# A change to a kernel

A Trainium2 kernel in raw Bass. Each change is traced through the code before it is run; then its result is given, and at the end why.

## The inputs

From the reference program:

~~~python
kernel_name = 'mk_adaln_ffn_d1_seqx_r2_4e7306'
~~~

The reference program's inputs, by name, type and shape:

~~~text
x: float32 [16, 512, 1024]
cond_1024: float32 [16, 512]
L0_cond_W3: float32 [512, 1024]
L0_cond_b3: float32 [1024]
L0_cond_W2: float32 [1024, 1024]
L0_cond_b2: float32 [1024]
L0_ffn_W_base: float32 [1024, 1024]
L0_ffn_b_base: float32 [1024]
L0_ffn_A_s: float32 [1024, 16]
L0_ffn_B_s: float32 [16, 1024]
L0_ffn_A_r: float32 [6, 1024, 16]
L0_ffn_B_r: float32 [6, 16, 1024]
L0_ffn_W_router: float32 [1024, 6]
L0_ffn_b_router: float32 [6]
~~~

## The kernel

This version passes the check below. Parts that the changes do not touch are left out, as marked.

~~~python
from contextlib import ExitStack
import concourse.bass as bass
from concourse import mybir
F32 = mybir.dt.float32
F32R = mybir.dt.float32r
ALU = mybir.AluOpType
ACT = mybir.ActivationFunctionType
AX = mybir.AxisListType
P = 128
NPROD = 7
H = 4
G11, G22, G12, G21 = range(4)
ONTO = (2, 3, 4, 6)
BATCH_OF = {G11: 0, G21: 0, G12: 1, G22: 1}
HALF_OF = {G11: 0, G21: 1, G12: 0, G22: 1}
C11, C12, C22, C21 = range(4)
GB, GA = range(2)
Q11, Q12, Q21, Q22 = range(4)
def adaln_ffn(nc, xT, condT, w3, w2, b2, wbase, bbase, acat, bcat, brouter, outT, E, R):
    NB, K, _, T = xT.shape
    NP = NB // 2
    D = K * P
    QK = w3.shape[1]
    AC = P
    assert E + (E + 1) * R <= AC
    TT = T // P
    HALF = K // 2
    OPS = NPROD * H
    LAST = NP - 1
    ALL = 2 * NP
    y_dram = nc.dram_tensor("y_scratch", (NB, K, P, T), F32, kind="Internal").ap()
    hw_dram = nc.dram_tensor("hw_scratch", (NB, AC, T), F32, kind="Internal").ap()
    logits_dram = nc.dram_tensor("logits_scratch", (NB, E, T), F32, kind="Internal").ap()
    gates_dram = nc.dram_tensor("gates_scratch", (NB, E, T), F32, kind="Internal").ap()
    with ExitStack() as ctx:
        def sb(name, shape, dt=F32, stack=ctx):
            return stack.enter_context(nc.sbuf_tensor(name, shape, dt))
        def sem(name):
            return ctx.enter_context(nc.semaphore(name))
# ... lines 40 to 96 left out
        earlier = sb("earlier", [P, E, E], F32, stage1)
# ... lines 98 to 108 left out
        stage2 = ExitStack()
        sb("pad5", [P, D], F32, stage2)
        low_raw = sb("low_raw", [AC, D], F32, stage2)
        sb("pad6", [P, T], F32, stage2)
        ha_raw = sb("ha_raw", [AC, T], F32, stage2)
        hb_raw = sb("hb_raw", [AC, T], F32, stage2)
        stage2.close()
        low_hi = sb("low_hi", [AC, D], F32R)
        low_lo = sb("low_lo", [AC, D], F32R)
        ha_hi = sb("ha_hi", [AC, T], F32R)
        ha_lo = sb("ha_lo", [AC, T], F32R)
        hb_lo = sb("hb_lo", [AC, T], F32R)
        hb_hi = sb("hb_hi", [AC, T], F32R)
        hd = sb("hd", [AC, T])
        ps = ctx.enter_context(nc.psum_tensor("ps", [P, 8, T], F32))
        Z_BANK = 4
        H_BANK = {GA: 6, GB: 7}
        Q_BANK, QT_BANK, WARM_BANK = 4, 6, 0
        q_tok = [ps[:, QT_BANK + h, 0:HALF * NB].rearrange("p (m b) -> p m b", b=NB) for h in range(2)]
        warm_set = sem("warm_set")
        cond_loaded = sem("cond_loaded")
        bias_loaded = sem("bias_loaded")
        w3_loaded = [sem(f"w3_loaded{n}") for n in range(2 * QK)]
        w2_loaded = [sem(f"w2_loaded{n}") for n in range(3 * H)]
        q_sum = sem("q_sum")
        q_copied = sem("q_copied")
        q_turned = sem("q_turned")
        q_biased = sem("q_biased")
        q_ready = sem("q_ready")
        first_hi_done = sem("first_hi_done")
        w2_hi_done = sem("w2_hi_done")
        s4_hi_done = sem("s4_hi_done")
        s3_hi_done = sem("s3_hi_done")
        a22_hi_done = sem("a22_hi_done")
        w2_lo_done = sem("w2_lo_done")
        s2_hi_done = sem("s2_hi_done")
        s1_hi_done = sem("s1_hi_done")
        s1_made = sem("s1_made")
        s2_made = sem("s2_made")
        s4_made = sem("s4_made")
        s3_made = sem("s3_made")
        const_step = sem("const_step")
        grow_set = sem("grow_set")
        x_loaded = [sem(f"x_loaded{t}") for t in range(4 * H)]
        first_sum = sem("first_sum")
        first_mean = sem("first_mean")
        first_x1 = sem("first_x1")
        x_scaled = {q: sem(f"x_scaled{q}") for q in (G11, G22, G21)}
        shift_made = [sem(f"shift_made{q}") for q in ("a1", "b2", "t1", "a2")]
        shift2_made = sem("shift2_made")
        t1_made = sem("t1_made")
        t2_made = sem("t2_made")
        t3_made = sem("t3_made")
        t4_made = sem("t4_made")
        hi_done = sem("hi_done")
        lo_done = sem("lo_done")
        op_used = sem("op_used")
        bank_done = sem("bank_done")
        p0_copied = sem("p0_copied")
        u2_copied = sem("u2_copied")
        u4_copied = sem("u4_copied")
        c11_done = sem("c11_done")
        relu_done = sem("relu_done")
        c12_done = sem("c12_done")
        c22_done = sem("c22_done")
        c21_done = sem("c21_done")
        buf1_stored = [sem(f"buf1_stored{j}") for j in range(H)]
        buf2_stored = [sem(f"buf2_stored{j}") for j in range(H)]
        buf3_stored = [sem(f"buf3_stored{j}") for j in range(H)]
        a_loaded = sem("a_loaded")
        a_hi_made = sem("a_hi_made")
        a_made = sem("a_made")
        yhi_done = sem("yhi_done")
        ylo_done = sem("ylo_done")
        y_used = sem("y_used")
        h_copied = sem("h_copied")
        logits_stored = sem("logits_stored")
        logits_loaded = sem("logits_loaded")
        gate_step = sem("gate_step")
        shift_ready = sem("shift_ready")
        exp_done = sem("exp_done")
        gates_ready = sem("gates_ready")
        gates_stored = sem("gates_stored")
        grow_loaded = sem("grow_loaded")
        hw_ready = sem("hw_ready")
        hw_stored = [sem("hwb_stored"), sem("hwa_stored")]
        wl_loaded = [sem(f"wl_loaded{n}") for n in range(NPROD)]
        wh_loaded = [sem(f"wh_loaded{n}") for n in range(NPROD)]
        wb_s1 = sem("wb_s1")
        wb_s2 = sem("wb_s2")
        wb_s4 = sem("wb_s4")
        wb_s3 = sem("wb_s3")
        wb_hi_done = sem("wb_hi_done")
        wb_lo_done = sem("wb_lo_done")
        low_loaded = sem("low_loaded")
        low_hi_done = sem("low_hi_done")
        low_done = sem("low_done")
        ha_loaded = sem("ha_loaded")
        hb_loaded = sem("hb_loaded")
        hd_loaded = sem("hd_loaded")
        hd_made = sem("hd_made")
        lr_hi_done = sem("lr_hi_done")
        lr_lo_done = sem("lr_lo_done")
        lr_done = sem("lr_done")
        c11_low = sem("c11_low")
        c11_out = sem("c11_out")
        x12_loaded = [sem(f"x12_loaded{j}") for j in range(H)]
        x22_added = sem("x22_added")
        x21_added = sem("x21_added")
        last_half_stored = sem("last_half_stored")
        def slot(g, n, k):
            return H * ((g + n) % 2) + k
        def op_no(g, n, k):
            return OPS * g + H * n + k + 1
        def used_no(g, n, k):
            return (H - 1) * (NPROD * g + n) + k + 1
        def group_no(g, n, j):
            return OPS * g + H * n + j + 1
        def four(g, j):
            return H * g + j + 1
        def scaled_no(i, q, k):
            return H * (i - (q == G11)) + k + 1
        def y_no(i, c, j):
            return 4 * H * i + H * c + j + 1
        def gate_no(i, w):
            return 2 * i + w + 1
        def loads(g, q, n=0):
            if g < NP:
                return 16 * (g + 1)
            return 16 * (NP + {G11: 1, G21: 1, G12: 3, G22: 2}[q] * (g - NP) + n + 1)
        tile = lambda q, k: H * q + k
        STEPS = 10
        WB_ORDER = (0, 1, 3, 2, 4, 5, 6)
        wb_no = lambda n, k: H * WB_ORDER.index(n) + k + 1
        block = ctx.enter_context(nc.Block())
        @block.sync
        def _(sp):
            def load_x(i, q, k):
                sp.dma_start(src[:, tile(q, k), :], xT[2 * i + BATCH_OF[q], H * HALF_OF[q] + k]
                             ).then_inc(x_loaded[tile(q, k)], 16)
            def load_y(p, q, k):
                if q == G11:
                    sp.wait_ge(buf1_stored[k], 16 * (2 * p + 1))
                elif q == G12:
                    sp.wait_ge(buf1_stored[k], 16 * (2 * p + 2))
                elif q == G22:
                    sp.wait_ge(buf3_stored[k], 16 * (p + 1))
                else:
                    sp.wait_ge(buf2_stored[k], 16 * (p + 1))
                sp.dma_start(src[:, tile(q, k), :], y_dram[2 * p + BATCH_OF[q], H * HALF_OF[q] + k]
                             ).then_inc(x_loaded[tile(q, k)], 16)
            def load_next(i, q, k):
                if i < LAST:
                    load_x(i + 1, q, k)
                else:
                    load_y(0, q, k)
            def load_w3(h, k):
                sp.dma_start(w3_raw[:, h, k], w3[h, k]).then_inc(w3_loaded[h * QK + k], 16)
            def load_w2(q, raw, k):
                sp.dma_start(raw[:, k, :], w2[q // 2, H * (q % 2) + k]).then_inc(w2_loaded[H * min(q, Q21) + k], 16)
            def load_quadrant(out, q, done):
                first = K * (q // 2) + H * (q % 2)
                sp.dma_start(out, wbase[first:first + H].rearrange("k p w -> p k w")).then_inc(done, 16)
            def store_logits(i, w):
                sp.wait_ge(h_copied, gate_no(i, w))
                sp.dma_start(logits_dram[2 * i + (w == GB)], h_sb[w][0:E, :]).then_inc(logits_stored, 16)
            def load_logits(i, w):
                n = gate_no(i, w)
                sp.wait_ge(logits_stored, 16 * n)
                if n > 1:
                    sp.wait_ge(exp_done, n - 1)
                sp.dma_start(logits[:], logits_dram[2 * i + (w == GB)].rearrange("e (p t) -> p e t", t=TT)
                             ).then_inc(logits_loaded, 16)
            def store_gates(i, w):
                sp.wait_ge(gates_ready, gate_no(i, w))
                sp.dma_start(gates_dram[2 * i + (w == GB)].rearrange("e (p t) -> p e t", t=TT), wtok[:]
                             ).then_inc(gates_stored, 16)
            def load_grow(i, w):
                n = gate_no(i, w)
                sp.wait_ge(gates_stored, 16 * n)
                if n > 1:
                    sp.wait_ge(hw_ready, n - 1)
                else:
                    sp.wait_ge(grow_set, 2)
                for e in range(E):
                    sp.dma_start(grow[E + e * R:E + (e + 1) * R, :],
                                 gates_dram[2 * i + (w == GB), e].partition_broadcast(R)).then_inc(grow_loaded, 16)
            def store_hw(i, w):
                sp.wait_ge(hw_ready, gate_no(i, w))
                sp.dma_start(hw_dram[2 * i + (w == GB)], h_sb[w][:]).then_inc(hw_stored[w], 16)
            load_w3(0, 0)
            load_w3(0, 2)
            load_w3(1, 0)
            load_x(0, G11, 0)
            load_w3(1, 2)
            for k in range(1, H):
                load_x(0, G11, k)
                load_w2(Q11, r11, k)
            for k in range(H):
                load_x(0, G21, k)
                load_w2(Q12, r12, k)
            for k in range(H):
                load_x(0, G12, k)
            for k in range(H):
                load_x(0, G22, k)
            for k in range(H):
                load_w2(Q21, r21, k)
                load_w2(Q22, r22, k)
            sp.dma_start(b2_sb[:], b2).then_inc(bias_loaded, 16)
            sp.dma_start(bb_sb[:], bbase).then_inc(bias_loaded, 16)
            sp.dma_start(br_sb[:], brouter.partition_broadcast(P)).then_inc(bias_loaded, 16)
            sp.dma_start(a_raw[:], acat).then_inc(a_loaded, 16)
            def store_c11(i, j):
                sp.wait_ge(relu_done, four(i, j))
                sp.dma_start(y_dram[2 * i, j], buf1[:, j, :]).then_inc(buf1_stored[j], 16)
            def pair(i):
# ... lines 325 to 328 left out
                if last:
                    sp.wait_ge(bank_done, group_no(i, 0, H - 1))
                    load_quadrant(wl_raw[:, 0], Q11, wl_loaded[0])
                for j in range(H if i > 0 else 2):
# ... lines 333 to 347 left out
                if last:
                    sp.wait_ge(bank_done, group_no(i, 2, H - 1))
                    load_quadrant(wl_raw[:, 2], Q21, wl_loaded[2])
                    load_quadrant(wh_raw[:, 2], Q22, wh_loaded[2])
# ... lines 352 to 360 left out
                for k in range(H):
                    sp.wait_ge(lo_done, op_no(i, 5, k))
                    load_next(i, G11, k)
                    if k == 0 and i > 0:
                        load_grow(i - 1, GA)
                    if k > 0:
# ... lines 367 to 374 left out
                for k in range(H):
                    sp.wait_ge(lo_done, op_no(i, 6, k))
                    load_next(i, G21, k)
                    if k == 0 and i > 0:
                        store_hw(i - 1, GA)
                    if k > 0:
# ... lines 381 to 388 left out
                if last:
                    sp.wait_ge(bank_done, group_no(i, 5, H - 1))
                    load_quadrant(wl_raw[:, 5], Q11, wl_loaded[5])
                    load_quadrant(wh_raw[:, 5], Q21, wh_loaded[5])
# ... lines 393 to 397 left out
            def load_ha(p):
                if p == 0:
                    sp.wait_ge(y_used, y_no(LAST, C21, H - 1))
                else:
                    sp.wait_ge(bank_done, group_no(NP + p - 1, 6, H - 1))
                sp.wait_ge(hw_stored[GA], 16 * (p + 1))
                sp.dma_start(ha_raw[:], hw_dram[2 * p]).then_inc(ha_loaded, 16)
            def load_hb(p):
                if p > 0:
                    sp.wait_ge(bank_done, group_no(NP + p - 1, 5, H - 1))
                    sp.wait_ge(hw_stored[GB], 16 * (p + 1))
                else:
                    sp.wait_ge(hw_stored[GB], 16 * NP)
                sp.dma_start(hb_raw[:], hw_dram[2 * p + 1]).then_inc(hb_loaded, 16)
            def load_hd(p):
                if p > 0:
                    sp.wait_ge(lr_lo_done, 3 * p)
                else:
                    sp.wait_ge(c21_done, four(LAST, H - 1))
                sp.dma_start(hd[:], hw_dram[2 * p]).then_inc(hd_loaded, 16)
            def pair2(p):
# ... lines 419 to 434 left out
                for k in range(H):
                    sp.wait_ge(lo_done, op_no(g, 3, k))
                    sp.dma_start(src[:, tile(G12, k), :], xT[2 * p, k]).then_inc(x_loaded[tile(G12, k)], 16)
                    if k == 1 and p == 0:
                        store_gates(LAST, GB)
                if p == 0:
# ... lines 441 to 492 left out
        def _(pool):
# ... lines 494 to 503 left out
            def shift_of(i, q, ks=range(H)):
                for k in ks:
                    if q == G12:
                        pool.wait_ge(t1_made, four(i, k))
                    else:
                        pool.wait_ge(x_scaled[q], scaled_no(i, q, k))
                at = slice(H * q + ks[0], H * q + ks[0] + len(ks))
                nc.gpsimd.tensor_scalar(shift[:, at], vsum[:, at], 1.0 / T, None,
                                        ALU.mult).then_inc(shift_made[q], len(ks))
            def shift2_of(i, ks=range(H)):
                k = ks[-1]
                pool.wait_ge(shift_made[G22], four(i, k))
                pool.wait_ge(shift_made[G12], four(i, k))
                nc.gpsimd.tensor_tensor(shift2[:, ks[0]:k + 1], shift[:, H * G22 + ks[0]:H * G22 + k + 1],
                                        shift[:, H * G12 + ks[0]:H * G12 + k + 1], ALU.subtract
                                        ).then_inc(shift2_made, len(ks))
            def w2_high(n, raw, k):
                nc.gpsimd.tensor_copy(w_hi[:, n, k, :], raw[:, k, :]).then_inc(w2_hi_done, 1)
# ... lines 522 to 538 left out
        def _(act):
            def x_scale(i, q, k):
                t = tile(q, k)
                act.wait_ge(x_loaded[t], 16 * (i + 1))
                if i == 0:
                    act.wait_ge(q_ready, 1 + HALF_OF[q])
                nc.scalar.activation(src[:, t, :], src[:, t, :], ACT.Identity,
                                     scale=qn[:, H * HALF_OF[q] + k, 2 * i + BATCH_OF[q]:2 * i + BATCH_OF[q] + 1],
                                     accum_out=vsum[:, t:t + 1]).then_inc(x_scaled[q], 1)
            def free(g, n, k):
                if k < H - 1:
                    act.wait_ge(op_used, used_no(g, n, k) - 2 * (H - 1))
                else:
                    act.wait_ge(bank_done, group_no(g, n, H - 1) - 2 * H)
            def high(g, n, k, first=False):
                func, source, shifted = ACT.Copy, src, False
                if n == 2:
                    source, t = buf3, k
# ... lines 557 to 565 left out
                elif g < NP:
                    act.wait_ge(shift_made[q], four(g - (n == 0), k))
                    shifted = True
                elif n == 3:
                    act.wait_ge(t1_made, four(g, k))
                else:
                    act.wait_ge(x_loaded[t], loads(g, q))
                    func = ACT.Copy if n == 0 else ACT.Relu
                if not first:
                    free(g, n, k)
                if shifted:
# ... lines 577 to 598 left out
            def copy_p0(g, j):
                act.wait_ge(bank_done, group_no(g, 0, j))
                if g > 0:
                    act.wait_ge(buf1_stored[j], 16 * 2 * g)
                if 0 < g <= NP:
                    act.wait_ge(y_used, y_no(g - 1, C12, j))
                nc.scalar.activation(buf1[:, j, :], ps[:, j, :], ACT.Copy).then_inc(p0_copied, 1)
            def copy_u2(g, j):
                act.wait_ge(bank_done, group_no(g, 2, j))
                if g > 0:
                    act.wait_ge(buf2_stored[j], 16 * g)
                if 0 < g <= NP:
                    act.wait_ge(y_used, y_no(g - 1, C21, j))
                nc.scalar.activation(buf2[:, j, :], ps[:, j, :], ACT.Copy).then_inc(u2_copied, 1)
            def copy_u4(g, j):
                act.wait_ge(bank_done, group_no(g, 3, j))
                if g == 0:
                    nc.scalar.activation(src[:, tile(G12, j), :], ps[:, j, :], ACT.Copy).then_inc(u4_copied, 1)
                    return
                act.wait_ge(t4_made, four(g, j))
                act.wait_ge(t3_made, four(g, j))
                act.wait_ge(lo_done, op_no(g, 2, j))
                nc.scalar.activation(buf3[:, j, :], ps[:, j, :], ACT.Copy).then_inc(u4_copied, 1)
            def relu(i, j):
                act.wait_ge(c11_done, four(i, j))
                nc.scalar.activation(buf1[:, j, :], buf1[:, j, :], ACT.Relu).then_inc(relu_done, 1)
            def c12(i, j):
                act.wait_ge(bank_done, group_no(i, 4, j))
                act.wait_ge(buf1_stored[j], 16 * (2 * i + 1))
                act.wait_ge(y_used, y_no(i, C11, j))
                nc.scalar.activation(buf1[:, j, :], ps[:, j, :], ACT.Relu, bias=b2_sb[:, j:j + 1]
                                     ).then_inc(c12_done, 1)
            def copy_h(i, w):
                act.wait_ge(y_used, y_no(i, C22 if w == GB else C21, H - 1))
                if i > 0:
                    act.wait_ge(hw_stored[w], 16 * i)
                nc.scalar.activation(h_sb[w][:], ps[0:AC, H_BANK[w], :], ACT.Copy).then_inc(h_copied, 1)
            def exponent(i, w):
                act.wait_ge(shift_ready, gate_no(i, w))
                nc.scalar.activation(ex[:], logits[:], ACT.Exp).then_inc(exp_done, 1)
            def first_hi(k):
                act.wait_ge(first_x1, k + 1)
                act.wait_ge(first_mean, k + 1)
                nc.scalar.activation(act_hi[:, slot(0, 0, k), :], src[:, tile(G11, k), :], ACT.Identity,
                                     bias=shift[:, tile(G11, k):tile(G11, k) + 1]).then_inc(hi_done, 1)
            def first_w2(k):
                act.wait_ge(w2_loaded[H * Q11 + k], 16)
                nc.scalar.activation(w_hi[:, 0, k, :], r11[:, k, :], ACT.Copy).then_inc(first_hi_done, 1)
            def first_total(k):
                t = tile(G11, k)
                act.wait_ge(x_loaded[t], 16)
                nc.scalar.activation(act_lo[:, slot(0, 1, k), :], src[:, t, :], ACT.Copy,
                                     accum_out=vsum[:, t:t + 1]).then_inc(first_sum, 1)
# ... lines 652 to 662 left out
            act.wait_ge(q_sum, 2)
            nc.scalar.activation(qrow[:, D // 2:D], ps[0:NB, Q_BANK + 1, :], ACT.Copy).then_inc(q_copied, 1)
            first_total(2)
            first_hi(1)
# ... lines 667 to 672 left out
            for k in range(1, H):
                x_scale(0, G21, k)
                high(0, 1, k - 1, True)
            high(0, 1, H - 1, True)
            for k in range(H):
                x_scale(0, G22, k)
            for j in range(H):
                copy_p0(0, j)
            def sum_high(n, raw, k):
                act.wait_ge(s2_made if n == 2 else s1_made, k + 1)
                nc.scalar.activation(w_hi[:, n, k, :], raw[:, k, :], ACT.Copy
                                     ).then_inc(s2_hi_done if n == 2 else s1_hi_done, 1)
# ... lines 685 to 693 left out
            def wb_high(n, k):
                if n == 3:
                    act.wait_ge(bank_done, group_no(LAST, 3, H - 1))
                    act.wait_ge(wb_s1, k + 1)
                elif n == 2:
# ... lines 699 to 707 left out
            def s3_high(k):
                act.wait_ge(s3_made, k + 1)
                nc.scalar.activation(w_hi[:, 5, k, :], r21[:, k, :], ACT.Copy).then_inc(s3_hi_done, 1)
            def pair(i):
# ... lines 712 to 773 left out
                else:
# ... lines 775 to 801 left out
                    for j in range(H):
# ... lines 803 to 805 left out
                        if j in (1, 2):
                            y_high(i, C11, j + 1)
                        if not last:
                            x_scale(i + 1, G22, j)
                    y_high(i, C12, 0)
                    c12(i, H - 1)
                    y_high(i, C12, 1)
                    for j in range(H):
                        high(i, 6, j)
                        if j >= 2:
                            y_high(i, C12, j)
                        if not last:
                            x_scale(i + 1, G11, j)
                        else:
                            wb_high(3, j)
                    y_high(i, C22, 0)
                    for j in range(H):
                        high(i + 1, 0, j)
                        if j > 0:
                            y_high(i, C22, j)
                        if not last:
                            x_scale(i + 1, G21, j)
                        else:
# ... lines 829 to 831 left out
            def lr_high_a(p):
                act.wait_ge(ha_loaded, 16 * (p + 1))
                if p > 0:
                    act.wait_ge(bank_done, group_no(NP + p - 1, 6, H - 1))
                nc.scalar.activation(ha_hi[:], ha_raw[:], ACT.Copy).then_inc(lr_hi_done, 1)
            def lr_high_b(p):
                act.wait_ge(hb_loaded, 16 * (p + 1))
                if p > 0:
                    act.wait_ge(bank_done, group_no(NP + p - 1, 5, H - 1))
                else:
                    act.wait_ge(gates_ready, 2 * NP)
                nc.scalar.activation(hb_hi[:], hb_raw[:], ACT.Copy).then_inc(lr_hi_done, 1)
            def lr_high_d(p):
                act.wait_ge(hd_made, p + 1)
                act.wait_ge(lr_done, four(p, H - 1))
                nc.scalar.activation(ha_hi[:], hd[:], ACT.Copy).then_inc(lr_hi_done, 1)
            def pair2(p):
                g = NP + p
                if p == 0:
                    y_high(LAST, C21, 0)
                for j in range(H):
                    high(g, 1, j)
                    if p == 0 and j == 0:
                        copy_h(LAST, GB)
                    elif p == 0:
# ... lines 857 to 866 left out
                if p == 0:
                    exponent(LAST, GB)
                    act.wait_ge(low_loaded, 16)
                    nc.scalar.activation(low_hi[:], low_raw[:], ACT.Copy).then_inc(low_hi_done, 1)
                lr_high_a(p)
                for j in range(H):
# ... lines 873 to 878 left out
                for j in range(H):
                    high(g, 4, j)
                    if j > 0:
                        copy_u4(g, j - 1)
                    if j == 2 and p > 0:
                        lr_high_b(p)
                if p == 0:
# ... lines 886 to 905 left out
        def _(dve):
            def condition(h):
                part = q1[:, h * HALF:(h + 1) * HALF, :]
                scaled = qn[:, h * HALF:(h + 1) * HALF, :]
                bias = b3_sb[:, h * HALF:(h + 1) * HALF].unsqueeze(2).to_broadcast([P, HALF, NB])
                dve.wait_ge(q_turned, h + 1)
                nc.vector.tensor_tensor(part, q_tok[h], bias, ALU.add).then_inc(q_biased, 1)
                dve.wait_ge(q_biased, 2 * h + 1)
                nc.vector.tensor_scalar(scaled, part, 0.0, float(T), ALU.max, ALU.mult).then_inc(q_biased, 1)
                nc.vector.tensor_scalar(part, part, 0.0, None, ALU.max).then_inc(q_ready, 1)
            def first_w2_low(k):
                dve.wait_ge(first_hi_done, k + 1)
                nc.vector.tensor_tensor(w_lo[:, 0, k, :], r11[:, k, :], w_hi[:, 0, k, :].bitcast(F32),
                                        ALU.subtract).then_inc(w2_lo_done, 1)
# ... lines 920 to 933 left out
            def low(g, n, k):
# ... lines 935 to 940 left out
                dve.wait_ge(hi_done, op_no(g, n, k))
                if g < NP and n in (0, 1, 3, 4):
                    nc.vector.scalar_tensor_tensor(act_lo[:, s, :], source, shift[:, t:t + 1],
                                                   act_hi[:, s, :].bitcast(F32), ALU.add,
                                                   ALU.subtract).then_inc(lo_done, 1)
                elif g >= NP and n in (1, 4):
                    nc.vector.scalar_tensor_tensor(act_lo[:, s, :], source, 0.0, act_hi[:, s, :].bitcast(F32),
                                                   ALU.max, ALU.subtract).then_inc(lo_done, 1)
# ... lines 949 to 980 left out
            def t3(g, k):
                t = tile(G11, k)
                dve.wait_ge(t2_made, four(g, k))
                if g < NP:
                    nc.vector.scalar_tensor_tensor(src[:, t, :], buf3[:, k, :], shift[:, t:t + 1], src[:, t, :],
                                                   ALU.subtract, ALU.subtract).then_inc(t3_made, 1)
                else:
                    nc.vector.tensor_tensor(src[:, t, :], buf3[:, k, :], src[:, t, :], ALU.subtract
                                            ).then_inc(t3_made, 1)
            def t4(g, k):
                dve.wait_ge(lo_done, op_no(g, 1, k))
                if g < NP:
                    t = tile(G21, k)
                    nc.vector.scalar_tensor_tensor(src[:, t, :], src[:, t, :], shift[:, t:t + 1], buf3[:, k, :],
                                                   ALU.add, ALU.subtract).then_inc(t4_made, 1)
                else:
                    nc.vector.scalar_tensor_tensor(src[:, tile(G21, k), :], src[:, tile(G21, k), :], 0.0,
                                                   buf3[:, k, :], ALU.max, ALU.subtract).then_inc(t4_made, 1)
            def add_bank(bank, bias, buf, done):
                nc.vector.scalar_tensor_tensor(buf, ps[:, bank, :], bias, buf, ALU.add, ALU.add).then_inc(done, 1)
            def c11(g, j):
                dve.wait_ge(p0_copied, four(g, j))
                dve.wait_ge(bank_done, group_no(g, 1, j))
                bias = b2_sb if g < NP else bb_sb
                add_bank(Z_BANK + (j % 2 if g > 0 else j), bias[:, j:j + 1], buf1[:, j, :], c11_done)
            def c22(g, j):
                dve.wait_ge(u4_copied, four(g, j))
                dve.wait_ge(bank_done, group_no(g, 5, j))
                bias = b2_sb if g < NP else bb_sb
                if g == 0:
                    dve.wait_ge(t4_made, j + 1)
                    nc.vector.scalar_tensor_tensor(buf3[:, j, :], ps[:, j, :], bias[:, H + j:H + j + 1],
                                                   src[:, tile(G12, j), :], ALU.add, ALU.add).then_inc(c22_done, 1)
                else:
                    add_bank(j, bias[:, H + j:H + j + 1], buf3[:, j, :], c22_done)
            def c21(g, j):
                dve.wait_ge(u2_copied, four(g, j))
                dve.wait_ge(bank_done, group_no(g, 6, j))
                bias = b2_sb if g < NP else bb_sb
                add_bank(j, bias[:, H + j:H + j + 1], buf2[:, j, :], c21_done)
            def y_low(i, c, j):
# ... lines 1022 to 1030 left out
                y = {C11: buf1, C12: buf1, C22: buf3, C21: buf2}[c][:, j, :]
                lo = {C11: buf1_lo, C12: buf1_lo, C22: buf3_lo, C21: buf2_lo}[c][:, j, :]
                hi = yhi[:, (y_no(i, c, j) - 1) % 2, :].bitcast(F32)
                if c in (C11, C12):
                    nc.vector.tensor_tensor(lo, y, hi, ALU.subtract).then_inc(ylo_done, 1)
                else:
                    nc.vector.scalar_tensor_tensor(lo, y, 0.0, hi, ALU.max,
                                                   ALU.subtract).then_inc(ylo_done, 1)
            over_experts = [P, TT, E]
            pairs = [P, TT, E, E]
            by_token = lambda v: v[:].rearrange("p e t -> p t e")
            def gate_logits(i, w):
                n = gate_no(i, w)
                dve.wait_ge(logits_loaded, 16 * n)
                tok = by_token(logits)
                nc.vector.tensor_tensor(tok, tok, br_sb[:, :].unsqueeze(1).to_broadcast(over_experts),
                                        ALU.add).then_inc(gate_step, 1)
                dve.wait_ge(gate_step, STEPS * (n - 1) + 1)
                nc.vector.reduce_max(lmax[:], tok, axis=AX.X).then_inc(gate_step, 1)
                dve.wait_ge(gate_step, STEPS * (n - 1) + 2)
                nc.vector.tensor_tensor(tok, tok, lmax[:, :].unsqueeze(2).to_broadcast(over_experts),
                                        ALU.subtract).then_inc(shift_ready, 1)
# ... lines 1053 to 1055 left out
                def then_next(ins):
                    step[0] += 1
                    ins.then_inc(gate_step, 1)
                    dve.wait_ge(gate_step, STEPS * (n - 1) + step[0])
# ... lines 1060 to 1078 left out
            def gate_apply(i, w):
                n = gate_no(i, w)
                h = h_sb[w]
                dve.wait_ge(grow_loaded, 16 * E * n)
                nc.vector.tensor_tensor(h[:], h[:], grow[:], ALU.mult).then_inc(hw_ready, 1)
            nc.vector.memset(zeros[:], 0.0).then_inc(warm_set, 1)
            dve.wait_ge(q_sum, 1)
            nc.vector.tensor_copy(qrow[:, 0:D // 2], ps[0:NB, Q_BANK, :]).then_inc(q_copied, 1)
            dve.wait_ge(cond_loaded, 16)
            condition(0)
            def first_scale(k):
                t = tile(G11, k)
                dve.wait_ge(x_loaded[t], 16)
                dve.wait_ge(q_ready, 1)
                dve.wait_ge(first_sum, k + 1)
                nc.vector.tensor_scalar(src[:, t, :], src[:, t, :], qn[:, k, 0:1], None,
                                        ALU.mult).then_inc(first_x1, 1)
                nc.vector.tensor_tensor(shift[:, t:t + 1], vsum[:, t:t + 1], q1[:, k, 0:1],
                                        ALU.mult).then_inc(first_mean, 1)
# ... lines 1098 to 1116 left out
            def sums(k):
                dve.wait_ge(w2_loaded[H * Q21 + k], 32)
                nc.vector.tensor_tensor(s12[:, k, :], r21[:, k, :], r22[:, k, :], ALU.add).then_inc(s1_made, 1)
                dve.wait_ge(s1_made, k + 1)
                nc.vector.tensor_tensor(s2[:, k, :], s12[:, k, :], r11[:, k, :], ALU.subtract).then_inc(s2_made, 1)
# ... lines 1122 to 1176 left out
            def wb_low(n, k):
                dve.wait_ge(wb_hi_done, wb_no(n, k))
                nc.vector.tensor_tensor(w_lo[:, n, k, :], wl_raw[:, 2 if n == 3 else n, k, :],
                                        w_hi[:, n, k, :].bitcast(F32), ALU.subtract).then_inc(wb_lo_done, 1)
            def wb_sum_1(k):
                dve.wait_ge(wl_loaded[2], 16)
                dve.wait_ge(wh_loaded[2], 16)
                nc.vector.tensor_tensor(wl_raw[:, 2, k, :], wl_raw[:, 2, k, :], wh_raw[:, 2, k, :],
                                        ALU.add).then_inc(wb_s1, 1)
            def wb_sum_2(k):
                dve.wait_ge(wb_lo_done, wb_no(3, k))
                dve.wait_ge(wh_loaded[2], 32)
                nc.vector.tensor_tensor(wl_raw[:, 2, k, :], wl_raw[:, 2, k, :], wh_raw[:, 2, k, :],
                                        ALU.subtract).then_inc(wb_s2, 1)
            def wb_sum_4(k):
                dve.wait_ge(wb_s2, k + 1)
                dve.wait_ge(wl_loaded[4], 16)
                nc.vector.tensor_tensor(wl_raw[:, 4, k, :], wl_raw[:, 4, k, :], wl_raw[:, 2, k, :],
                                        ALU.subtract).then_inc(wb_s4, 1)
            def wb_sum_3(k):
                dve.wait_ge(wl_loaded[5], 16)
                dve.wait_ge(wh_loaded[5], 16)
                nc.vector.tensor_tensor(wl_raw[:, 5, k, :], wl_raw[:, 5, k, :], wh_raw[:, 5, k, :],
                                        ALU.subtract).then_inc(wb_s3, 1)
            def pair(i):
# ... lines 1202 to 1275 left out
                else:
                    for j in range(H):
                        low(i + 1, 0, j)
                        if j > 0 and i == LAST:
                            y_low(i, C22, j)
                            c21(i, j - 1)
# ... lines 1282 to 1284 left out
                        t1(i + 1, j)
                        if i == LAST and j < H - 1:
                            wb_sum_2(j + 1)
                if i == LAST:
# ... lines 1289 to 1292 left out
            def lr_low_a(p):
                dve.wait_ge(lr_hi_done, 3 * p + 1)
                nc.vector.tensor_tensor(ha_lo[:], ha_raw[:], ha_hi[:].bitcast(F32),
                                        ALU.subtract).then_inc(lr_lo_done, 1)
            def lr_low_b(p):
                dve.wait_ge(hb_loaded, 16 * (p + 1))
                dve.wait_ge(hd_loaded, 16 * (p + 1))
                nc.vector.tensor_tensor(hd[:], hd[:], hb_raw[:], ALU.subtract).then_inc(hd_made, 1)
                dve.wait_ge(hd_made, p + 1)
                dve.wait_ge(lr_hi_done, 3 * p + 2)
                nc.vector.tensor_tensor(hb_lo[:], hb_raw[:], hb_hi[:].bitcast(F32),
                                        ALU.subtract).then_inc(lr_lo_done, 1)
            def lr_low_d(p):
                dve.wait_ge(lr_hi_done, 3 * p + 3)
                nc.vector.tensor_tensor(ha_lo[:], hd[:], ha_hi[:].bitcast(F32), ALU.subtract).then_inc(lr_lo_done, 1)
            def c11_add_low(p, j):
                dve.wait_ge(c11_done, four(NP + p, j))
                dve.wait_ge(lr_done, four(p, j))
                nc.vector.tensor_tensor(buf1[:, j, :], ps[:, Z_BANK + j % 2, :], buf1[:, j, :],
                                        ALU.add).then_inc(c11_low, 1)
            def c11_add_x(p, j):
                dve.wait_ge(c11_low, four(p, j))
                dve.wait_ge(x_loaded[tile(G12, j)], loads(NP + p, G12, 1))
                nc.vector.tensor_tensor(buf1[:, j, :], src[:, tile(G12, j), :], buf1[:, j, :],
                                        ALU.add).then_inc(c11_out, 1)
            def c12_out(p, j):
                dve.wait_ge(bank_done, group_no(NP + p, 4, j))
                dve.wait_ge(x12_loaded[j], 16 * (p + 1))
                add_bank(j, bb_sb[:, j:j + 1], buf1[:, j, :], c12_done)
            def u4_add_x(p, j):
                dve.wait_ge(u4_copied, four(NP + p, j))
                dve.wait_ge(x_loaded[tile(G12, j)], loads(NP + p, G12, 2))
                nc.vector.tensor_tensor(buf3[:, j, :], src[:, tile(G12, j), :], buf3[:, j, :],
                                        ALU.add).then_inc(x22_added, 1)
            def u2_add_x(p, j):
                dve.wait_ge(u2_copied, four(NP + p, j))
                dve.wait_ge(x_loaded[tile(G22, j)], loads(NP + p, G22, 1))
                nc.vector.tensor_tensor(buf2[:, j, :], src[:, tile(G22, j), :], buf2[:, j, :],
                                        ALU.add).then_inc(x21_added, 1)
            def pair2(p):
# ... lines 1333 to 1336 left out
                for j in range(H):
                    low(g, 1, j)
                    if p == 0 and j > 0:
                        y_low(LAST, C21, j)
                    t2(g, j)
                for j in range(H):
                    low(g, 2, j)
                    if p == 0 and j == 0:
                        gate_logits(LAST, GB)
                    if j == H - 1:
                        if p == 0:
                            dve.wait_ge(low_hi_done, 1)
                            nc.vector.tensor_tensor(low_lo[:], low_raw[:], low_hi[:].bitcast(F32),
                                                    ALU.subtract).then_inc(low_done, 1)
                            lr_low_a(p)
# ... lines 1352 to 1358 left out
                for j in range(H):
# ... lines 1360 to 1362 left out
                    if j > 0:
                        c11_add_low(p, j - 1)
                    if j == 0 and p == 0:
                        gate_weights(LAST, GB)
                    elif j == 2 and p == 0:
                        gate_logits(LAST, GA)
                c11_add_low(p, H - 1)
# ... lines 1370 to 1375 left out
                        wb_low(4, j)
                        if j == 2:
                            gate_weights(LAST, GA)
                lr_low_b(p)
                if p == 0:
                    for k in range(H):
                        wb_sum_3(k)
                    for j in range(H):
                        low(g, 5, j)
                        wb_low(5, j)
                for j in range(H):
                    if p > 0:
                        low(g, 5, j)
                    elif j == 0:
                        c12_out(p, j)
                    u4_add_x(p, j)
                    u2_add_x(p, j)
                    if j > 0:
                        c12_out(p, j if p == 0 else j - 1)
                if p > 0:
                    c12_out(p, H - 1)
                for j in range(H):
                    low(g, 6, j)
                    if j > 0:
                        dve.wait_ge(x22_added, four(p, j - 1))
                        c22(g, j - 1)
                    if j == 2:
                        lr_low_d(p)
                    if p == 0:
                        wb_low(6, j)
                dve.wait_ge(x22_added, four(p, H - 1))
                c22(g, H - 1)
                if p == 0:
                    gate_apply(LAST, GA)
                dve.wait_ge(x21_added, four(p, H - 1))
                for j in range(H):
                    if p < LAST:
                        low(g + 1, 0, j)
                    if j > 0:
                        c21(g, j - 1)
                    if p < LAST:
                        t1(g + 1, j)
            for p in range(NP):
                pair2(p)
            dve.wait_ge(bank_done, group_no(ALL - 1, 6, H - 1))
            for h in range(2):
                part = slice(h * T // 2, (h + 1) * T // 2)
                nc.vector.scalar_tensor_tensor(buf2[:, H - 1, part], ps[:, H - 1, part], bb_sb[:, K - 1:K],
                                               buf2[:, H - 1, part], ALU.add, ALU.add).then_inc(c21_done, 1)
        @block.tensor
        def _(pe):
            def three(out, wh, wl, a_h, a_l, start, stop, onto=False):
                nc.tensor.matmul(out, wh, a_h, start=start, stop=False, skip_group_check=onto)
                nc.tensor.matmul(out, wh, a_l, start=False, stop=False, skip_group_check=onto)
                return nc.tensor.matmul(out, wl, a_h, start=False, stop=stop, skip_group_check=onto)
            def project(h, ks):
                for k in ks:
                    pe.wait_ge(w3_loaded[h * QK + k], 16)
                    mm = nc.tensor.matmul(ps[0:NB, Q_BANK + h, :], cond_sb[:, k, :], w3_raw[:, h, k, :],
                                          start=(k == 0), stop=(k == QK - 1))
                if k == QK - 1:
                    mm.then_inc(q_sum, 1)
            def turn(h):
                pe.wait_ge(q_copied, h + 1)
                for m in range(HALF):
                    cols = slice((h * HALF + m) * P, (h * HALF + m + 1) * P)
                    tr = nc.tensor.transpose(q_tok[h][:, m, :], qrow[:, cols], ident[0:NB, 0:NB])
                tr.then_inc(q_turned, 1)
            def warm(count):
                for _ in range(count):
                    nc.tensor.matmul(ps[:, WARM_BANK, :], zeros[:, 0:P], zeros[:], start=True, stop=True)
            pe.wait_ge(warm_set, 1)
            warm(6)
            pe.wait_ge(cond_loaded, 16)
            project(0, range(QK))
            project(1, (0,))
            pe.wait_ge(const_step, 3)
            turn(0)
            project(1, range(1, QK))
            warm(1)
            def bank_free(g, n, j):
                if n == 0:
                    if g > 0:
                        pe.wait_ge(c21_done, four(g - 1, j))
                elif n == 1:
                    if g == 0:
                        pe.wait_ge(q_ready, 2)
                    elif j >= 2:
                        pe.wait_ge(c11_done, four(g, j - 2))
                    elif g == 1:
                        pe.wait_ge(c11_done, H)
                    elif g <= NP:
                        pe.wait_ge(c11_done, four(g - 1, j + 2))
                    else:
                        pe.wait_ge(c11_low, four(g - NP - 1, j + 2))
                elif n == 2:
                    pe.wait_ge(p0_copied, four(g, j))
                elif n == 3:
                    pe.wait_ge(u2_copied, four(g, j))
                elif n == 4:
                    pe.wait_ge(u4_copied, four(g, j))
                elif n == 5:
                    pe.wait_ge(c12_done, four(g, j))
                else:
                    pe.wait_ge(c22_done, four(g, j))
            def group(g, n, j, low_rank=None):
                bank_free(g, n, j)
                bank = j if n != 1 else Z_BANK + j % 2
                cols = slice(j * P, (j + 1) * P)
                for k in range(H):
                    if j == 0:
                        pe.wait_ge(lo_done, op_no(g, n, k))
                        if g == 0:
                            pe.wait_ge(w2_lo_done, H * n + k + 1)
                        elif g == NP:
                            pe.wait_ge(wb_lo_done, wb_no(n, k))
                    s = slot(g, n, k)
                    mm = three(ps[:, bank, :], w_hi[:, n, k, cols], w_lo[:, n, k, cols], act_hi[:, s, :],
                               act_lo[:, s, :], k == 0 and n not in ONTO, k == H - 1 and low_rank is None, n in ONTO)
                    if j == H - 1 and k < H - 1:
                        mm.then_inc(op_used, 1)
                if low_rank is not None:
                    f, count, hi, lo = low_rank
                    if j == 0:
                        pe.wait_ge(lr_lo_done, count)
                    cols = slice((H * f + j) * P, (H * f + j + 1) * P)
                    mm = three(ps[:, bank, :], low_hi[:, cols], low_lo[:, cols], hi[:, :], lo[:, :], False, True,
                               n in ONTO)
                mm.then_inc(bank_done, 1)
            def first_groups(n):
                onto = n in ONTO
                for k in range(H):
                    pe.wait_ge(lo_done, op_no(0, n, k))
                    pe.wait_ge(w2_lo_done, H * n + k + 1)
                    for j in range(H):
                        if k == 0:
                            bank_free(0, n, j)
                        cols = slice(j * P, (j + 1) * P)
                        mm = three(ps[:, Z_BANK + j if n == 1 else j, :], w_hi[:, n, k, cols], w_lo[:, n, k, cols],
                                   act_hi[:, slot(0, n, k), :], act_lo[:, slot(0, n, k), :], k == 0 and not onto,
                                   k == H - 1, onto)
                        if k == H - 1:
                            mm.then_inc(bank_done, 1)
                    if k < H - 1:
                        mm.then_inc(op_used, 1)
                    if k == 0 and n == 0:
                        turn(1)
            def project_y(i, c, j):
                w = GA if c in (C11, C21) else GB
                f = j if c in (C11, C12) else H + j
                if f == 0:
                    if i > 0:
                        pe.wait_ge(h_copied, gate_no(i - 1, w))
                    else:
                        pe.wait_ge(c11_done, H_BANK[w] - Z_BANK + 1)
                pe.wait_ge(ylo_done, y_no(i, c, j))
                buf = {C11: buf1_lo, C12: buf1_lo, C22: buf3_lo, C21: buf2_lo}[c]
                s = (y_no(i, c, j) - 1) % 2
                cols = slice(f * AC, (f + 1) * AC)
                three(ps[0:AC, H_BANK[w], :], a_hi[:, cols], a_lo[:, cols], yhi[:, s, :], buf[:, j, :],
                      f == 0, f == K - 1).then_inc(y_used, 1)
            def pair(i):
                if i == 0:
                    for n in range(3):
                        first_groups(n)
                else:
                    for j in range(H):
                        group(i, 0, j)
                        project_y(i - 1, C21, j)
                    for j in range(H):
                        group(i, 1, j)
                    for j in range(H):
                        group(i, 2, j)
                for j in range(H):
                    group(i, 3, j)
                tiles = [(c, j) for c in (C11, C12, C22) for j in range(H)]
                late = int(i == 0)
                for n in (4, 5, 6):
                    for j in range(H):
                        group(i, n, j)
                        at = H * (n - 4) + j - late
                        if at >= 0:
                            project_y(i, *tiles[at])
                if late:
                    project_y(i, *tiles[-1])
            for i in range(NP):
                pair(i)
            def low_rank_c11(p, j):
                if j == 0:
                    if p == 0:
                        pe.wait_ge(low_done, 1)
                    pe.wait_ge(lr_lo_done, 3 * p + 1)
                if j < 2:
                    pe.wait_ge(c11_done, four(NP + p, j + 2))
                else:
                    pe.wait_ge(c11_low, four(p, j - 2))
                cols = slice(j * P, (j + 1) * P)
                three(ps[:, Z_BANK + j % 2, :], low_hi[:, cols], low_lo[:, cols], ha_hi[:, :], ha_lo[:, :],
                      True, True).then_inc(lr_done, 1)
            def pair2(p):
                g = NP + p
                for j in range(H):
                    group(g, 0, j)
                    if p == 0:
                        project_y(LAST, C21, j)
                for j in range(H):
                    group(g, 1, j)
                for j in range(H):
                    group(g, 2, j)
                    low_rank_c11(p, j)
                for j in range(H):
                    group(g, 3, j)
                for j in range(H):
                    group(g, 4, j, (0, 3 * p + 2, hb_hi, hb_lo))
                for j in range(H):
                    group(g, 5, j, (1, 3 * p + 2, hb_hi, hb_lo))
                for j in range(H):
                    group(g, 6, j, (1, 3 * p + 3, ha_hi, ha_lo))
            for p in range(NP):
                pair2(p)
def kernel(x, cond_1024, L0_cond_W3, L0_cond_b3, L0_cond_W2, L0_cond_b2, L0_ffn_W_base, L0_ffn_b_base, L0_ffn_A_s,
           L0_ffn_B_s, L0_ffn_A_r, L0_ffn_B_r, L0_ffn_W_router, L0_ffn_b_router):
    import numpy as np
    import concourse.bacc as bacc
    from concourse import mybir as mb
    from concourse.bass_utils import run_bass_kernel_spmd as run
    x, cond, w3, b3, w2, b2, wbase, bbase, a_s, b_s, a_r, b_r, w_router, b_router = (
# ... lines 1603 to 1609 left out
    columns = lambda v: v.reshape(k, P).T
# ... lines 1611 to 1626 left out
    arrays = {f"in_{n}": np.ascontiguousarray(a) for n, a in arrays.items()}
    nc = bacc.Bacc("TRN2", target_bir_lowering=False, num_devices=1, dynamic_dma_scratch_size=1024)
    args = [nc.dram_tensor(n, a.shape, mb.dt.from_np(a.dtype), kind="ExternalInput").ap() for n, a in arrays.items()]
    out = nc.dram_tensor("outT", (nb, k, P, t), mb.dt.from_np(x.dtype), kind="ExternalOutput").ap()
    adaln_ffn(nc, *args, out, e, r)
    got = run(nc, [arrays], core_ids=[0]).results[0]["outT"]
    return np.ascontiguousarray(got.reshape(nb, d, t).transpose(0, 2, 1))
~~~

## The check

Each version is built for the chip and then run in the instruction-level simulator with its race detector on. The run must end, and the outputs must be finite and agree with the reference within bounds. A version can fail by a data race, a semaphore race, a deadlock, NaN or inf, wrong values, a read of memory that it has not written, or a refusal by the build. The simulator fills memory that was never written with NaN and refuses most reads of bytes that still belong to an earlier tile.

## Change 1, to the kernel above

~~~diff
--- before.py
+++ after.py
@@ -1478,6 +1478,14 @@
                     pe.wait_ge(c12_done, four(g, j))
                 else:
                     pe.wait_ge(c22_done, four(g, j))
+            def row_tiles(r):
+                for t in range(H):
+                    j = (t + r) % H
+                    rows = slice(t * 32, (t + 1) * 32)
+                    cols = slice((H + j) * P, (H + j + 1) * P)
+                    mm = nc.tensor.matmul(ps[:, j, :], low_lo[rows, cols], ha_hi[rows, :], start=False, stop=r == H - 1,
+                                          skip_group_check=True)
+                return mm
             def group(g, n, j, low_rank=None):
                 bank_free(g, n, j)
                 bank = j if n != 1 else Z_BANK + j % 2
@@ -1494,6 +1502,25 @@
                                act_lo[:, s, :], k == 0 and n not in ONTO, k == H - 1 and low_rank is None, n in ONTO)
                     if j == H - 1 and k < H - 1:
                         mm.then_inc(op_used, 1)
+                    if low_rank is not None and n == 6 and j == 2:
+                        if k == 0:
+                            pe.wait_ge(lr_lo_done, low_rank[1])
+                            bank_free(g, n, H - 1)
+                        row_tiles(k)
+                if low_rank is not None and n == 6:
+                    f, count, hi, lo = low_rank
+                    if j == 0:
+                        pe.wait_ge(lr_lo_done, count)
+                    cols = slice((H * f + j) * P, (H * f + j + 1) * P)
+                    nc.tensor.matmul(ps[:, bank, :], low_hi[:, cols], hi[:, :], start=False, stop=False,
+                                     skip_group_check=True)
+                    mm = nc.tensor.matmul(ps[:, bank, :], low_hi[:, cols], lo[:, :], start=False, stop=True,
+                                          skip_group_check=True)
+                    if j == 2:
+                        mm.then_inc(bank_done, 3)
+                    elif j > 2:
+                        mm.then_inc(bank_done, 1)
+                    return
                 if low_rank is not None:
                     f, count, hi, lo = low_rank
                     if j == 0:
~~~

### Trace

**1. Hunks.**
- Hunk 1 adds `row_tiles(r)` on PE: four matmuls with 32 contraction rows each. They read `low_lo[32t:32t+32, cols]` and `ha_hi[32t:32t+32, :]` and write bank `(t+r)%4` with `start=False`.
- Hunk 2a, inside the k loop of `group`: for a low-rank group with `n == 6` and `j == 2`, it waits on `lr_lo_done` and runs `bank_free(g, 6, 3)` at k=0, then calls `row_tiles(k)` on each k.
- Hunk 2b: for `n == 6` with low rank, it replaces the closing `three` by two matmuls (`low_hi` by `hi`, `low_hi` by `lo`). It adds 0, 0, 3, 1 to `bank_done` for j=0..3 and returns.

**2. Which calls are affected.** `group(g, 6, j, (1, 3 * p + 3, ha_hi, ha_lo))` in `pair2` is the only call with n=6 and a low rank. Calls in `pair` pass `low_rank=None`. Calls with n=4 and n=5 fall through to the old block. Here f=1, so the old columns were `(4 + j) * P`, and the new `row_tiles` columns `(H + j) * P` match. The operand is `ha_hi` in both.

**3. Is the sum complete?** The old low-rank part is low_hi·hi + low_hi·lo + low_lo·hi. The first two remain for every j. For low_lo·hi:
- r=0: t=0,1,2,3 go to banks 0,1,2,3.
- r=1: they go to banks 1,2,3,0.
- r=2: they go to banks 2,3,0,1.
- r=3: they go to banks 3,0,1,2.

Bank 0 thus receives t=0 (r=0), t=3 (r=1), t=2 (r=2) and t=1 (r=3); bank 3 receives t=3,2,1,0. Each bank gets all four 32-row slices once, which adds up to the 128-row contraction (AC=128). The column block follows the bank's j and not t, so no slice lands in another output block.

**4. Does accumulation hold?** n=6 is in `ONTO`, so its matmuls never carry `start`. The n=5 group opened each bank with `start` at k=0, and all 128 output partitions and T columns were written, so the bits are set. The Trainium skill (PSUM page) states that a matmul without `first_mm` adds where the bit is set. Bank 3 receives its row tiles before its own main products, and addition order only changes rounding. `stop=True` at r=3 ahead of further adds has no effect on the bits by the same page, and `skip_group_check=True` is set on every new matmul. No wrong value follows.

**5. Is bank 3 still being read when the first row tile hits it?** At j=2, k=0, `bank_free(g, n, H - 1)` waits `c22_done >= four(g, 3)`. That is the DVE `add_bank` reading bank 3 after group 5. Banks 0, 1 and 2 had the same wait at their own j. A later reader of these banks is `c21`, after group 6. Closed by that wait.

**6. Can the early wait for c22(g, 3) deadlock?** DVE in `pair2` runs low(g,6,0..3), with c22 of j-1, `lr_low_d` at j=2 and, for p=0, `wb_low(6, j)`; then c22(g,3).
- PE at j=0 has already waited for all four `lo_done` and, at p=0, `wb_lo_done` up to `wb_no(6, 3)`. At j=0 it also waited `lr_lo_done >= 3p+3`. DVE is therefore already at c22(g,3) when PE reaches j=2.
- c22(g,3) needs `x22_added`, from earlier DVE instructions; `u4_copied`, which PE needed for group 4; and `bank_done` of group (g,5,3), which is issued earlier on PE.

None needs anything from group 6, so no cycle forms. Some lines of `pair2` are left out, but these waits are printed.

**7. bank_done counts.** Before group 6 the count is 28g+24. j=0 and j=1 now add nothing, j=2 adds 3 (28g+27), and j=3 adds 1 (28g+28). `c21(g, 0)` waits 28g+25, and `c21(g, 1)` and `c21(g, 2)` wait 28g+26 and 28g+27; all are met at j=2. `c21(g, 3)` waits 28g+28.

Could a reader start before the row tiles finish? The increment sits on the low_hi·lo matmul, which comes after `row_tiles(3)`. The TensorE page of the Trainium skill says matmuls complete in program order, so banks 0 and 1 are final then. Only PE increments this semaphore, in order, so every wait still names one increment that it needs.

An increment of 3 is a compute increment above 1. `then_inc(shift_made, len(ks))` has a default length of 4, which shows the form on GpSimd; the Trainium skill's remark on increments of 1 is no stated refusal for a matmul.

**8. Does deferring banks 0 and 1 stall anyone PE waits for?** c21(g,0) sits in DVE after c22(g,3), so DVE work that PE needs in j=1..3 is already past. ACT `high(g, 6, 3)` waits for group 4's `bank_done` by `- 2 * H`. `high(g+1, 0, 3)` waits for group 5's. PE needs c21 only in group (g+1, 0). Nothing inside j=0..2 depends on the withheld counts.

**9. Row tiles in one bank.** The PSUM page warns that different row tiles must not access one bank at the same time. In each round the four banks differ. Between rounds come three full-height matmuls into bank 2 (k=1,2,3), and these occupy all four row groups. Does a full matmul overlap a row tile into bank 2? At r=2, t=0 writes bank 2 right after a full matmul, but it needs row group 0, which that matmul also uses. After r=0, t=2 wrote bank 2 and the following full matmul needs row group 2. After r=3, t=3 wrote bank 2 and the following full matmul needs row group 3. The shared row group orders each pair.

**10. Operands.** Both row-tile operands are F32R in SBUF, start at the same partition 0/32/64/96, and have 32 rows; the skill lists 96 among the allowed starts. The output covers 128 partitions and one bank. No printed line shows how the builder treats F32R at row 96.

**11. Who wrote the data?** `low_lo` is complete: `low_rank_c11` waited `low_done` on PE. `ha_hi` for this use comes from `lr_high_d`; `lr_low_d` waits for it before adding to `lr_lo_done`, and PE waits 3p+3. The next overwrite, `lr_high_a(p+1)`, waits for `bank_done` of group (g,6,3), behind every row tile. `low_lo` is not rewritten.

**12. Weighing.** Counts, sums, bank ownership and data lifetimes all close. The riskiest new access is the early row tile into bank 3, closed by `bank_free(g, n, H - 1)`. Next is the row-tile sharing of banks, closed by the rotation `(t + r) % H` and the full-height matmuls between rounds. What remains open is builder treatment of the 32-row F32R tiles. The forecast is that the version passes.

Verdict before the run: it passes the check (chance of passing: 80 in 100).

### Result

The version failed with a data race.

~~~text
PsumBankConflict: PSUM bank conflict (core 0): PE WRITE(ps) and the earlier PE WRITE(ps) both use PSUM bank 1, partitions 0-31, and nothing orders them: the earlier instruction is PE instruction #3452 and engine PE is only synchronized with PE instructions through #3419. PSUM collision: two Tensor Engine matmuls from different row tiles (stationary operands at SBUF partitions 32 and 0, tiling mode 32x128) write the same PSUM bank quadrant (partitions 0-127 and 0-127) without ordering. The PE array runs different row tiles of one tiling mode concurrently; on trn2 this is NRT error 1004 (PSUM_COLLISION) at 4 or more fp32 columns per matmul and silently wrong sums at 1-2 columns.
Prior Instruction I-13185 :  PE Matmult out=[dt.float32@ps_set+512:[[4096, 128], [1, 512]]] in=[dt.float32r@ha_hi_set+16384:[[512, 32], [1, 512]], dt.float32r@low_lo_set+33408:[[1024, 32], [1, 128]]] start_tensor_calc=False stop_tensor_calc=False tile_size=(32, 128) tile_position=(32, 0) 
Current Instruction I-13191 :  PE Matmult out=[dt.float32@ps_set+512:[[4096, 128], [1, 512]]] in=[dt.float32r@ha_hi_set:[[512, 32], [1, 512]], dt.float32r@low_lo_set+640:[[1024, 32], [1, 128]]] start_tensor_calc=False stop_tensor_calc=False tile_size=(32, 128) tile_position=(0, 0) 
~~~

## Trying a fix

Step 9 looks only at bank 2. Round r=0 sends t=1 (current stationary position 32) to bank 1, as prior instruction I-13185, PE #3452. Three full-height matmuls into bank 2 follow, and round r=1 sends t=0 (position 0) to bank 1, as I-13191. PE is synchronized only through #3419, so neither the rotation `(t + r) % H` nor the full-height matmuls order the two. The call `row_tiles(k)`, made without a wait between rounds, sets this off. Every bank meets the same hazard between all successive rounds. A repair can supply a completion wait on PE before rounds 1 to 3. One increment on a round's last tile suffices, because matmuls complete in program order. The call site serves best, since `low_rank[1]` gives the count there and rounds stay concurrent inside.

~~~diff
--- before.py
+++ after.py
@@ -211,4 +211,5 @@
         lr_lo_done = sem("lr_lo_done")
         lr_done = sem("lr_done")
+        rows_done = sem("rows_done")
         c11_low = sem("c11_low")
         c11_out = sem("c11_out")
@@ -1507,5 +1508,9 @@
                             pe.wait_ge(lr_lo_done, low_rank[1])
                             bank_free(g, n, H - 1)
-                        row_tiles(k)
+                        if k > 0:
+                            pe.wait_ge(rows_done, low_rank[1] - 3 + k)
+                        tiled = row_tiles(k)
+                        if k < H - 1:
+                            tiled.then_inc(rows_done, 1)
                 if low_rank is not None and n == 6:
                     f, count, hi, lo = low_rank
~~~

Rounds 0 to 2 each add 1, so pair p starts at 3p, and rounds 1 to 3 wait for 3p+1 to 3p+3, which is `low_rank[1] - 3 + k`. Each wait names an increment already issued on PE, so no deadlock forms, and all later increments follow it in order. Between pairs, `bank_done` and `c21_done` order the banks. One more semaphore fits. The remaining risk is a fault hidden behind the first, such as the increment of 3. Chance of passing: 88 in 100.

The patched version passed the check.

The pass confirms that a completion wait before each of rounds 1 to 3 closes the reported race, and the increment of 3 stands too. The patch cures the fault, though it was not run on a chip. It gives up any overlap between successive rounds. "Step 9 looks only at bank 2" is false within a round: step 9 also says "In each round the four banks differ".

## Why change 1 failed

The Trainium skill's PSUM page decides: software must order different row tiles that write one bank. Before the change the closing `three` used all 128 rows, so queue order was enough. Chip harm is unclear: the measured collision is between tiles of one tiling mode, and these runs do not settle whether the full-height matmuls in between keep them apart.

The trace in hindsight. Step 9 went wrong. It quoted the right warning and checked the tiles of one round against each other, then compared row tiles only with the full-height matmuls in bank 2, closing with "The shared row group orders each pair". It never paired a tile of one round with a tile of the next.

Step 3 had already written the list of banks for every round, which was enough to find the pair. Treating a shared row group as an ordering was an assumption, and even so it speaks only of a row tile against a full-height matmul, not of two different row tiles. Step 12 repeated the error by naming the rotation and the full-height matmuls as the closing lines.

Step 6 overstated one point for p > 0: the waits met at j=0 show that low(g,6,3) is done, but c22(g,2) may still be ahead of c22(g,3) until `bank_free(g, n, j)` at the start of j=2 has waited for it. This forms no cycle. The count arithmetic of step 7 holds, and the patched version keeps the early bank 3 wait and the increment of 3.

To carry over. When row-tiled matmuls rotate over PSUM banks, list the bank of every tile in every round and look for a completion wait or an explicit drain between any two different row tiles of one tiling mode that write one bank and quadrant. Issue order and full-height matmuls in between did not count as order for this checker.
